# A change to a kernel

A Trainium2 kernel in raw Bass. Each change is traced through the code before it is run; then its result is given, and at the end why.

## The inputs

From the reference program:

~~~python
kernel_name = 'mk_sandwich_d1_jaxref_r8_7ae69b'
~~~

The reference program's inputs, by name, type and shape:

~~~text
L0_attn_x: float32 [2, 2048, 128]
L0_attn_qkv_w: float32 [128, 384]
L0_attn_qkv_b: float32 [384]
L0_attn_rq_w: float32 [128, 32]
L0_attn_rq_b: float32 [32]
L0_attn_rkv_w: float32 [128, 64]
L0_attn_rkv_b: float32 [64]
L0_attn_rout_w: float32 [32, 128]
L0_attn_rout_b: float32 [128]
L0_attn_out_w: float32 [128, 128]
L0_attn_out_b: float32 [128]
L0_attn_gl_w: float32 [8, 1]
L0_attn_gr_w: float32 [8, 1]
L0_ffn_W_router: float32 [128, 4]
L0_ffn_W1: float32 [4, 128, 512]
L0_ffn_b1: float32 [4, 512]
L0_ffn_Wo: float32 [512, 128]
L0_ffn_bo: float32 [128]
L0_ffn_ln_gamma: float32 [128]
L0_ffn_ln_beta: float32 [128]
~~~

## The kernel

This version passes the check below. Parts that the changes do not touch are left out, as marked.

~~~python
from contextlib import ExitStack
import concourse.bass as bass
from concourse import mybir
F32 = mybir.dt.float32
BF16 = mybir.dt.bfloat16
F32R = mybir.dt.float32r
ACT = mybir.ActivationFunctionType
ALU = mybir.AluOpType
AX = mybir.AxisListType
P = 128
B, S, D = 2, 2048, 128
T = B * S
NB = T // P
BB = S // P
H, HD = 16, 8
LH, LHD, LD = 4, 8, 32
NLAT = 64
LCH = S // NLAT
PC = P // LCH
E, I = 4, 512
IT = I // P
CH = 512
NCH = T // CH
CT = CH // P
RING = 8
OCT = NB // RING
LATW = PC * (RING - 1) + NLAT
SLOTS = H // 2
HALF_ROWS = P // 2
LC = 2
STORES = 16 * 3
LOADS = 13
RUNS = ((0, 3), (3, 2), (5, 1))
MROW = 6 * HD
KALL = MROW + 2
NEG = -float(2 ** 100)
SCALE = HD ** -0.5
HZ = HD + 1
# ... lines 39 to 45 stand in the diff
class Step:
    def __init__(self, i, k, period, count):
        self.i, self.k, self.period, self.count = i, k, period, count
    def __add__(self, d):
        return Step(self.i, self.k + d, self.period, self.count)
    def __sub__(self, d):
        return self + (-d)
    def mod(self, m):
        return self.k % m
    def times(self, a, b=0):
        if isinstance(self.i, int):
            return a * (self.period * self.i + self.k) + b
        return self.i * (a * self.period) + (a * self.k + b)
    def over(self, m, a=1, b=0):
        whole = a * (self.k // m) + b
        return whole if isinstance(self.i, int) else self.i * (a * self.period // m) + whole
    @property
    def live(self):
        return not isinstance(self.i, int) or 0 <= self.period * self.i + self.k < self.count
LAG = 5
class Signal:
    def __init__(self, sem, owner, per=1):
        self.sem, self.owner, self.per, self.credit = sem, owner, per, LAG * per
    def after(self, step, k=None):
        k = self.per if k is None else k
        if isinstance(step.i, int) and step.times(1) >= step.count:
            step, k = Step(0, step.count - 1, step.period, step.count), self.per
        value = step.times(self.per, k + self.credit)
        return max(value, 0) if isinstance(value, int) else value
def stand(eng, passed):
    eng.sem_inc(passed, 1)
def keep_warm(nc, bank, filler, count):
    for _ in range(count):
        nc.tensor.matmul(bank, filler[:, 0:P], filler[:], start=True, stop=True)
def open_signals(eng, name, signals):
    for sig in signals:
        if sig.owner == name:
            eng.sem_inc(sig.sem, sig.credit)
class Held:
    def __init__(self, sb, sb_attend):
        self.of_ffn(sb)
        self.of_attend(sb_attend)
    def of_attend(self, sb):
        self.wout = sb("wout", [D, D])
        self.bout = sb("bout", [P, D])
        self.minus1 = sb("minus1", [P, H])
        self.brout = sb("brout", [P, H, HZ])
        self.maskq = sb("maskq", [P, 2, 2 * P])
        self.maskk_f = sb("maskk_f", [P, 2 * P])
        self.maskk = sb("maskk", [P, 2, P], BF16)
        self.valid = sb("valid", [P, 2, OCT])
        early = sb("early", [P, 8 * CH])
        self.split = early[:, 0:6 * CH].bitcast(BF16).rearrange("p (u s a t) -> p u s a t", u=2, s=2, a=3)
        self.rqs = early[0:LD, 6 * CH:8 * CH].rearrange("p (u t) -> p u t", u=2)
        self.w1 = early[:, 0:E * I].rearrange("p (e i) -> p e i", e=E)
        self.sel_f = early[0:3 * E, E * I:E * I + E * P].rearrange("p (e q) -> p e q", e=E)
        self.b1f = early[0:3 * E, E * I + E * P:E * I + E * P + I]
        self.qst = sb("qst", [P, SLOTS, RING * P], BF16)
        self.kst = sb("kst", [P, SLOTS, RING * P], BF16)
        self.vst = sb("vst", [P, NB, H, VW])
        self.rqT = sb("rqT", [P, BB * P])
    def of_ffn(self, sb):
        self.wr = sb("wr", [D, E])
        self.w1hi = sb("w1hi", [D, E, I], F32R)
        self.w1lo = sb("w1lo", [D, E, I], F32R)
        self.wo = sb("wo", [P, IT, D])
        self.b1rest = sb("b1rest", [3 * E, I])
        self.b1rest2 = sb("b1rest2", [3 * E, I])
# ... lines 114 to 122 left out
class InputNorm:
    def __init__(self, nc, sb, sem, X, eps_col, mhalf):
        self.nc, self.X, self.eps_col, self.mhalf = nc, X, eps_col, mhalf
# ... lines 126 to 142 left out
    def deviations(self, pool, n):
        u = n.mod(2)
        pool.wait_ge(self.s_st.sem, self.s_st.after(n))
        self.nc.gpsimd.tensor_tensor(self.ve[:], self.mv[:, u, :, 1], self.eps_col[:], ALU.add)\
            .then_inc(self.s_rs.sem, 1)
        pool.wait_ge(self.s_rs.sem, self.s_rs.after(n, 1))
        self.nc.gpsimd.tensor_tensor(self.rstd[:, u], self.ve[:], self.mhalf[:], ALU.pow).then_inc(self.s_rs.sem, 1)
    def apply(self, dve, n):
        u = n.mod(2)
        dve.wait_ge(self.s_rs.sem, self.s_rs.after(n))
        for t in range(CT):
            last = self.nc.vector.tensor_scalar(self.xf[:, u, t], self.X[:, n.times(CT, t), :],
                                                self.mv[:, u, t, 0:1], self.rstd[:, u, t:t + 1],
                                                ALU.subtract, ALU.mult)
# ... lines 157 to 175 left out
def sandwich(nc, x, qkv_w, qkv_b, rq_w, rq_b, rkv_w, rkv_b, rout_w, rout_b, out_w, out_b, gl_w, gr_w,
             W_router, W1, b1, Wo, bo, ln_gamma, ln_beta,
             c_ident, c_maskq, c_maskk, c_valid, c_heads, c_latrow, c_latcol, c_inpool, c_sel, c_third, c_prio, out):
    with ExitStack() as ctx:
# ... lines 180 to 188 left out
        eps_col = sb("eps_col", [P, CT])
        eps12_col = sb("eps12_col", [P, CT])
        mhalf = sb("mhalf", [P, CT])
# ... lines 192 to 196 left out
        norm = InputNorm(nc, sb, lambda name: ctx.enter_context(nc.semaphore(name)), X, eps_col, mhalf)
# ... lines 198 to 200 left out
        held = Held(sb, lambda name, shape, dt=F32: until_attend.enter_context(nc.sbuf_tensor(name, shape, dt)))
# ... lines 202 to 209 left out
        for_attend += [(held.wout[32 * g:32 * g + 32], by_group[g]) for g in range(4)]
# ... lines 211 to 217 left out
        project(nc, x_dram, qkv_w, qkv_b, rq_w, rq_b, rkv_w, rkv_b, rout_w, rout_b, gl_w, gr_w, c_ident, c_inpool, c_heads, for_attend, held,
                ident, identb, filler, eps_col, eps12_col, mhalf, X, lat_k, lat_v, scratch, s_load, s_out)
        attend(nc, held, for_ffn, norm, ident, identb, filler, eps_col, mhalf, X, lat_k, lat_v, scratch, s_load, s_out)
        until_attend.close()
        ffn(nc, held, norm, ident, filler, eps_col, eps12_col, mhalf, X, out_dram)
def bcast_rows(ap):
    return ap.partition_broadcast(P)
def project(nc, x_dram, qkv_w, qkv_b, rq_w, rq_b, rkv_w, rkv_b, rout_w, rout_b, gl_w, gr_w, c_ident, c_inpool, c_heads, for_attend, held,
            ident, identb, filler, eps_col, eps12_col, mhalf, X, lat_k, lat_v, scratch, s_load, s_out):
    with ExitStack() as ctx:
# ... lines 228 to 366 left out
        def _(dve):
            open_signals(dve, "dve", signals)
            nc.vector.memset(filler[:], 1.0).then_inc(s_filler, 1)
            nc.vector.memset(eps_col[:], EPS).then_inc(s_consts, 1)
            nc.vector.memset(eps12_col[:], LN_EPS).then_inc(s_consts, 1)
            nc.vector.memset(mhalf[:], -0.5).then_inc(s_consts, 1)
# ... lines 373 to 387 left out
            def norm(c):
# ... lines 389 to 391 left out
                for t in range(CT):
                    last = nc.vector.tensor_scalar(xn[:, u, t, :], X[:, c.times(CT, t), :], mv[:, u, t, 0:1],
                                                   rstd[:, u, t:t + 1], ALU.subtract, ALU.mult)
                last.then_inc(s_xn.sem, 1)
            def evacuate(c):
                u = c.mod(2)
                for side, (bias, bank, ready) in enumerate(((bq, psQ, s_q), (bk, psK, s_k))):
                    dve.wait_ge(s_hi.sem, s_hi.after(c, side + 1))
                    dve.wait_ge(s_lo.sem, s_lo.after(c - 2, side + 1))
                    nc.vector.scalar_tensor_tensor(out=resid[:, u, side], in0=bank[:], scalar=bias[:, 0:1],
                                                   in1=split[:, u, side, 2 * side], op0=ALU.add,
                                                   op1=ALU.subtract).then_inc(s_res.sem, 1)
                dve.wait_ge(s_v.sem, s_v.after(c))
                nc.vector.tensor_tensor(
                    held.vst[:, c.times(CT):c.times(CT, CT), :, 0:HD], psV[:].rearrange("p (t h e) -> p t h e", t=CT, h=H),
                    bv[:].rearrange("p (h e) -> p h e", h=H).unsqueeze(1).broadcast_to([P, CT, H, HD]),
                    ALU.add).then_inc(s_vt.sem, 1)
                nc.vector.tensor_tensor(
                    held.vst[:, c.times(CT):c.times(CT, CT), :, HD], psW[:, 0:CT * H].rearrange("p (t h) -> p t h", t=CT),
                    bvg[:].unsqueeze(1).broadcast_to([P, CT, H]), ALU.add).then_inc(s_vt.sem, 1)
            def per_gate(tile, side):
                return glr[0:tile.shape[0], side].unsqueeze(1).broadcast_to([tile.shape[0], H, HD])
            def gate_of_values():
                dve.wait_ge(s_w, all_weights)
                for k, tile in enumerate((wqkv[:, 2 * D:3 * D], bv[:])):
                    nc.vector.tensor_tensor(by_gl[:, k], tile.rearrange("p (h e) -> p h e", h=H), per_gate(tile, 0),
                                            ALU.mult).then_inc(s_gl, 1)
                nc.vector.tensor_scalar(nbrq[:], brq[:], -SCALE, None, ALU.mult).then_inc(s_gl, 1)
                dve.wait_ge(s_gl, 2)
                for k, out in enumerate((wvg, bvg)):
                    nc.vector.tensor_reduce(out[:], by_gl[:, k], AX.X, ALU.add).then_inc(s_gl, 1)
                dve.wait_ge(s_gl, 5)
            def gate_of_remote():
                dve.wait_ge(s_later, 16 * len(later))
                for k, (tile, out) in enumerate(((wrout, routz), (brout_row, held.brout))):
                    rows = tile[:].rearrange("p (h e) -> p h e", h=H)
                    nc.vector.tensor_copy(out[:, :, 0:HD], rows)
                    nc.vector.scalar_tensor_tensor(out=by_gr[0:tile.shape[0], k], in0=rows, scalar=-1.0,
                                                   in1=per_gate(tile, 1), op0=ALU.mult, op1=ALU.mult).then_inc(s_gr, 1)
                dve.wait_ge(s_gr, 2)
                for k, out in enumerate((routz, held.brout)):
                    nc.vector.tensor_reduce(out[:, :, HD], by_gr[0:out.shape[0], k], AX.X, ALU.add).then_inc(s_gr, 1)
# ... lines 434 to 447 left out
            nc.vector.tensor_scalar(pooled[:], psL[:, 2 * P:2 * P + B * NLAT], 1.0 / LCH, None, ALU.mult).then_inc(s_latc, 1)
            dve.wait_ge(s_later, 16 * len(later))
            dve.wait_ge(s_lat, 2)
            nc.vector.tensor_scalar(rkT[:], psL[0:LD, 0:B * NLAT], brk[:, 0:1], None,
                                    ALU.add).then_inc(s_latc, 1)
            nc.vector.tensor_scalar(rvT[:], psL[0:LD, P:P + B * NLAT], brv[:, 0:1], None,
                                    ALU.add).then_inc(s_latc, 1)
# ... lines 455 to 458 left out
            for b in range(B):
                nc.vector.tensor_tensor(rv_half[:, b], per_head(rvT, b)[:, :, 0:HALF_LAT], rows[:, :, 0:HALF_LAT],
                                        ALU.mult)
                nc.vector.tensor_tensor(rv_bd[:, b], per_head(rvT, b), rows, ALU.mult).then_inc(s_latc, 1)
            for b in range(B):
                nc.vector.tensor_tensor(lat_k[0:LD, b].rearrange("r (h l) -> r h l", h=LH),
                                        per_head(rkT, b), rows, ALU.mult).then_inc(s_latc, 1)
# ... lines 466 to 469 left out
        def _(pool):
# ... lines 471 to 474 left out
            def deviations(c):
# ... lines 476 to 478 left out
                nc.gpsimd.tensor_tensor(var_eps[:, u], mv[:, u, :, 1], eps_col[:], ALU.add).then_inc(s_rstd.sem, 1)
                pool.wait_ge(s_rstd.sem, s_rstd.after(c, 1))
                nc.gpsimd.tensor_tensor(rstd[:, u], var_eps[:, u], mhalf[:], ALU.pow).then_inc(s_rstd.sem, 1)
# ... lines 482 to 494 left out
        def _(act):
# ... lines 496 to 499 left out
            nc.scalar.activation(warm[:], eps_col[:], ACT.Copy)
# ... lines 501 to 606 left out
def attend(nc, held, for_ffn, norm, ident, identb, filler, eps_col, mhalf, X, lat_k, lat_v, scratch, s_load, s_out):
    with ExitStack() as ctx:
# ... lines 609 to 618 left out
        wout, bout, brout, minus1 = held.wout, held.bout, held.brout, held.minus1
# ... lines 620 to 630 left out
        both = sb("both", [P, 4, 2, H, HZ])
# ... lines 632 to 643 left out
        mixedT = sb("mixedT", [P, P])
        y = sb("y", [P, 2, D])
        ystats = sb("ystats", [P, 6])
        ymv = sb("ymv", [P, 2, 2])
        yve = sb("yve", [P, 1])
        yrstd = sb("yrstd", [P, 1])
        ybias = sb("ybias", [P, 1])
# ... lines 651 to 656 left out
        psC = ps("psC", [P, 512])
        psRem = psC[:, 0:H * HZ]
# ... lines 659 to 676 left out
        s_sel = signal("s_sel", "pool", len(SELECTED))
# ... lines 678 to 681 left out
        s_local = signal("s_local", "dve")
# ... lines 683 to 696 left out
        s_mixTc = signal("s_mixTc", "act")
        s_proj = signal("s_proj", "pe")
        s_y = signal("s_y", "dve")
        s_ystats = signal("s_ystats", "dve", 2)
        s_yrstd = signal("s_yrstd", "pool", 3)
        s_yn = signal("s_yn", "act")
# ... lines 703 to 749 left out
        def _(pe):
# ... lines 751 to 759 left out
                    last = nc.tensor.matmul(bank[:, a], q, kst[rows, slot, ring(n - 1, 2)], start=True, stop=True)
                else:
                    nc.tensor.matmul(bank[:, a, 0:P], q, kst[rows, slot, ring(n - 1)], start=True, stop=True)
                    last = nc.tensor.matmul(bank[:, a, P:2 * P], q, kst[rows, slot, ring(n)], start=True, stop=True)
                if a == 1:
                    last.then_inc(s_S.sem, 1)
            def beside(bank, x, columns):
                rows = slice(x * HALF_ROWS, (x + 1) * HALF_ROWS)
                nc.tensor.matmul(bank[:, 0:columns], filler[rows, 0:P], filler[rows, 0:columns], start=True, stop=True)
            def sides_of(n):
                return (0, 1) if n.mod(BB) else (1,)
            def masked(n, g):
                return n.mod(BB) == 0 or g not in SELECTED
            def mask_t(n, g):
                sides = sides_of(n)
                pe.wait_ge(s_exp.sem, s_exp.after(n, g + 1 - 2))
                nc.tensor.matmul(psST[g % 2][:].rearrange("p a (s q) -> p a s q", s=2)[:, :, sides[0]:2], identb[:],
                                 maskk[:, sides[0]:2].unsqueeze(1).broadcast_to([P, 2, len(sides), P]),
                                 start=True, stop=False)
            def score_t(n, g, a):
                if a == 0 and not masked(n, g):
                    pe.wait_ge(s_exp.sem, s_exp.after(n, g + 1 - 2))
                unit = g ^ 1
                bank, slot = psST[g % 2], unit // 2 * 2 + a
                rows = slice(unit % 2 * HALF_ROWS, unit % 2 * HALF_ROWS + KALL)
                for side in sides_of(n):
                    last = nc.tensor.matmul(bank[:, a, side * P:(side + 1) * P],
                                            kst[rows, slot, ring(n - 1 + side)], qst[rows, slot, ring(n)],
                                            start=not masked(n, g),
                                            stop=(not masked(n, g) or (a == 1 and side == 1)))
                if a == 1:
                    last.then_inc(s_ST.sem, 1)
            def values(n, G):
                pe.wait_ge(s_exp.sem, s_exp.after(n, 2 * G + 2))
                cleared = [k + 1 for k, unit in enumerate(SELECTED) if unit // 2 == G]
                if cleared:
                    pe.wait_ge(s_sel.sem, s_sel.after(n, cleared[-1]))
                if G == 0:
                    pe.wait_ge(s_pvs.sem, s_pvs.after(n - 1))
                    if n.k == 0:
                        pe.wait_ge(s_consts, 1)
                sides = sides_of(n)
                for side in sides:
                    for t in range(4):
                        unit, a = 2 * G + t // 2, t % 2
                        last = nc.tensor.matmul(
                            psPV[32 * t:32 * t + VW, G * P:(G + 1) * P],
                            vst[:, n.k - 1 + side, SLOTS * (t // 2) + 2 * G + a, :],
                            probs[:, unit, (2 * a + side) * P:(2 * a + side + 1) * P],
                            start=(side == sides[0]), stop=(side == 1), skip_group_check=True)
                last.then_inc(s_pv.sem, 1)
            def emit(s):
                for g in range(UN):
                    if s.live and masked(s, g):
                        mask_t(s, g)
                    if (s + 2).live and g == 0 and (s + 2).mod(LC) == 0:
                        n = s + 2
                        pe.wait_ge(s_load[n.mod(RING) // LC], n.over(RING, 16 * LOADS, 16 * LOADS))
                    if s.live and g == 0:
                        pe.wait_ge(s_mrow[s.mod(2)], s.over(2, 2 * 16, 2 * 16))
                    if s.live and not (s + 2).live and g == 0:
                        pe.wait_ge(s_max.sem, s_max.after(step(0, NB - 1)))
                    for a in range(2):
                        if (s + 2).live:
                            score(s + 2, g, a)
                            if not s.live:
                                beside((psA, psC)[(g + 1) % 2], (g + 1) % 2, 2 * P)
                        if s.live:
# ... lines 828 to 833 stand in the diff
                        pe.wait_ge(s_mixTc.sem, s_mixTc.after(n - 2))
                        for f in range(lat_of(n) // HALF_LAT):
                            last = nc.tensor.transpose(psLP[:, f * P:(f + 1) * P],
                                                       lprob[:, f * P:(f + 1) * P], ident[:])
                        last.then_inc(s_lpT.sem, 1)
                    if g == 1 and (s - 1).live:
                        values(s - 1, 3)
                    if g == 2 and (s - 1).live:
                        n = s - 1
                        pe.wait_ge(s_lpTc.sem, s_lpTc.after(n))
                        pe.wait_ge(s_y.sem, s_y.after(n - 2))
                        parts = (0, 1) if lat_of(n) == NLAT else (2,)
                        for f, part in enumerate(parts):
                            last = nc.tensor.matmul(psRem, lprobT[:, f, :], lat_v[:, n.k // BB, part, :],
                                                    start=(f == 0), stop=(part == parts[-1]))
                        last.then_inc(s_rem.sem, 1)
                    if g == 2 and s.live:
                        pe.wait_ge(s_lexp.sem, s_lexp.after(s - 1))
                        stand(pe, s_pass_pe)
                        nc.tensor.matmul(psA[:, 0:LH * lat_of(s)], rqT[:, s.mod(BB) * P:(s.mod(BB) + 1) * P],
                                         lat_k[:, s.k // BB].rearrange("r (h l) -> r h l", h=LH)[:, :, 0:lat_of(s)],
                                         start=True, stop=True).then_inc(s_lsc.sem, 1)
                    if g == 3 and (s + 1).live:
                        n = s + 1
                        pe.wait_ge(s_neg.sem, s_neg.after(n))
                        pe.wait_ge(s_lpTc.sem, s_lpTc.after(s - 1))
                        nc.tensor.transpose(psM, mparts[:, n.mod(2)].rearrange("p x a h -> p (x a h)"),
                                            identb[:]).then_inc(s_mT.sem, 1)
                    if g == 3 and s.live:
                        values(s, 0)
                    if g == 4 and (s - 2).live:
                        n = s - 2
                        if not (s - 1).live:
                            keep_warm(nc, last_bank, filler, 15)
                        pe.wait_ge(s_mix.sem, s_mix.after(n))
                        if (s + 1).live:
                            pe.wait_ge(s_mTc.sem, s_mTc.after(s + 1))
                        nc.tensor.transpose(psMix, mixed[:], ident[:]).then_inc(s_mixT.sem, 1)
                    if g == 4 and (s - 1).live:
                        n = s - 1
                        pe.wait_ge(s_pvs.sem, s_pvs.after(n))
                        pe.wait_ge(s_remote.sem, s_remote.after(n))
                        for G in range(4):
                            last = nc.tensor.transpose(psC[:, G * P:(G + 1) * P],
                                                       pvs[:, n.mod(2), G * P:(G + 1) * P], ident[:])
# ... lines 879 to 890 stand in the diff
            keep_warm(nc, last_bank, filler, 11)
        @block.vector
        def _(dve):
            open_signals(dve, "dve", signals + norm.signals)
            def maximum(n, g, a):
                mask = maskq[:, 0 if n.mod(BB) else 1]
                if a == 0:
                    dve.wait_ge(s_S.sem, s_S.after(n, g + 1))
                    if g == 0:
                        dve.wait_ge(s_neg.sem, s_neg.after(n - 2))
                    stand(dve, s_pass_dve)
                h = 2 * g + a
                taken = nc.vector.tensor_tensor_reduce(added[:, 2 * (g % 2) + a], psS[g % 2][:, a], mask, 1.0, NEG * 4,
                                                       ALU.add, ALU.max, rowmax[:, n.mod(2), h:h + 1])
                if a == 1:
                    taken.then_inc(s_max.sem, 1)
            def prepare(k):
                b1f, b1hi, b1mid, b1rest, b1rest2 = held.b1f, held.b1hi, held.b1mid, held.b1rest, held.b1rest2
                if k == 0:
                    dve.wait_ge(s_ffn, 16 * len(for_ffn))
                    done = nc.vector.tensor_copy(b1hi[:], b1f[:])
                elif k < 9:
                    dve.wait_ge(s_b1, k)
                if k == 1:
                    done = nc.vector.tensor_tensor(b1rest[:], b1f[:], b1hi[:], ALU.subtract)
                elif k == 2:
                    done = nc.vector.tensor_copy(b1mid[:], b1rest[:])
                elif k == 3:
                    done = nc.vector.tensor_tensor(b1rest2[:], b1rest[:], b1mid[:], ALU.subtract)
                elif k == 4:
                    done = nc.vector.tensor_scalar(b1f[:], b1hi[:], held.third[:, 0:1], None, ALU.mult)
                elif k == 5:
                    done = nc.vector.tensor_scalar(b1rest[:], b1mid[:], held.third[:, 1:2], None, ALU.mult)
                elif k == 6:
                    done = nc.vector.tensor_scalar(b1hi[:], b1rest2[:], held.third[:, 2:3], None, ALU.mult)
                elif k == 7:
                    done = nc.vector.tensor_tensor(b1mid[:], b1rest[:], b1hi[:], ALU.add)
                elif k == 8:
                    done = nc.vector.tensor_tensor(held.b1p[:], b1f[:], b1mid[:], ALU.add)
                elif 9 <= k < 9 + E:
                    e = k - 9
                    dve.wait_ge(s_w1hi, e + 1)
                    done = nc.vector.tensor_tensor(held.w1lo[:, e], held.w1[:, e], held.w1hi[:, e].bitcast(F32),
                                                   ALU.subtract)
                if k < 9 + E:
                    done.then_inc(s_b1, 1)
            def emit(s):
                for g, a in ((g, a) for g in range(UN) for a in range(2)):
                    if (s + 2).live:
                        maximum(s + 2, g, a)
                    if (s.k, g, a) == (-1, UN - 1, 1):
                        nc.vector.memset(psPV[:], 0.0).then_inc(s_consts, 1)
                    if a == 0 and isinstance(s.i, int) and PREPARE <= s.k < PREPARE + 2:
                        prepare(UN * (s.k - PREPARE) + g)
                    if (g, a) == (1, 0) and isinstance(s.i, int) and s.k > NB:
                        norm.apply(dve, chunk(s.k - NB - 1))
# ... lines 947 to 953 stand in the diff
                        nc.vector.bn_aggr(ymv[:, n.mod(2)], ystats[:]).then_inc(s_ystats.sem, 1)
                    if (g, a) == (0, 0) and (s - 2).live:
                        n = s - 2
                        dve.wait_ge(s_ez.sem, s_ez.after(n))
                        nc.vector.tensor_scalar(ez1[:], ez[:], 1.0, None, ALU.add).then_inc(s_gate.sem, 1)
                    if (g, a) == (0, 1) and (s - 2).live:
                        n = s - 2
                        dve.wait_ge(s_gate.sem, s_gate.after(n, 1))
                        nc.vector.reciprocal(gate[:, n.mod(2)], ez1[:]).then_inc(s_gate.sem, 1)
                    if (g, a) == (3, 0) and (s - 1).live:
                        n = s - 1
                        dve.wait_ge(s_rem.sem, s_rem.after(n))
                        dve.wait_ge(s_mix.sem, s_mix.after(n - 4))
                        halves = "p (x g e) -> p g x e"
                        nc.vector.tensor_tensor(both[:, n.mod(4), 1].rearrange("p (g x a) e -> p g x (a e)", x=2, g=4),
                                                psRem.rearrange(halves, x=2, g=4),
                                                brout[:].rearrange("p h e -> p (h e)").rearrange(halves, x=2, g=4),
                                                ALU.add).then_inc(s_remote.sem, 1)
                    if (g, a) == (3, 1) and s.live:
                        dve.wait_ge(s_lsc.sem, s_lsc.after(s))
                        nc.vector.tensor_reduce(lmin[:, s.mod(2)], per_lat(psA, s), AX.X, ALU.min)\
                          .then_inc(s_lmin.sem, 1)
                    heads = psC[:].rearrange("p (h e) -> p h e", h=H)
                    if (g, a) == (4, 1) and (s - 1).live:
                        n = s - 1
                        dve.wait_ge(s_pvT.sem, s_pvT.after(n))
                        sums = heads[:, :, HZ:VW]
                        if n.mod(RING) == 0:
                            nc.vector.tensor_scalar(den[:].unsqueeze(2), sums, 1e-30, None, ALU.max)\
                              .then_inc(s_first, 1)
                            dve.wait_ge(s_first, n.over(RING, 2, 1))
                            nc.vector.reciprocal(den[:], den[:]).then_inc(s_first, 1)
                            dve.wait_ge(s_first, n.over(RING, 2, 2))
                            nc.vector.tensor_scalar(rden[:], den[:], valid[:, 0, bass.ds(n.over(RING), 1)],
                                                    None, ALU.mult).then_inc(s_den.sem, 1)
                        else:
                            nc.vector.reciprocal(rden[:].unsqueeze(2), sums).then_inc(s_den.sem, 1)
                    if (g, a) == (5, 0) and (s - 1).live:
                        n = s - 1
                        dve.wait_ge(s_den.sem, s_den.after(n))
                        nc.vector.tensor_tensor(both[:, n.mod(4), 0], heads[:, :, 0:HZ],
                                                rden[:].unsqueeze(2).broadcast_to([P, H, HZ]),
                                                ALU.mult).then_inc(s_local.sem, 1)
                    if (g, a) == (6, 0) and s.live:
                        dve.wait_ge(s_lexp.sem, s_lexp.after(s))
                        dve.wait_ge(s_lprob.sem, s_lprob.after(s - 1))
                        nc.vector.reciprocal(lrs[:], lsum[:]).then_inc(s_lrs.sem, 1)
                        if s.mod(RING) == 0:
# ... lines 1002 to 1014 stand in the diff
        @block.gpsimd
        def _(pool):
            open_signals(pool, "pool", signals + norm.signals)
            def select(n, g):
                if n.mod(BB) == 0:
                    pool.sem_inc(s_sel.sem, 1)
                    return
                pool.wait_ge(s_exp.sem, s_exp.after(n, g + 1))
                stand(pool, s_pass_pool)
                before, own = (probs[:, g ^ 1].rearrange("p (a side q) -> p a side q", a=2, side=2)[:, :, side]
                               for side in range(2))
                nc.gpsimd.affine_select(out=before, in_=before, compare_op=ALU.is_gt, fill=0.0, base=0,
                                        pattern=[[0, 2], [1 - P, P]], channel_multiplier=P)
                nc.gpsimd.affine_select(out=own, in_=own, compare_op=ALU.is_gt, fill=0.0, base=0,
                                        pattern=[[0, 2], [1, P]], channel_multiplier=-1).then_inc(s_sel.sem, 1)
            def emit(s):
                if (s + 1).live:
                    n = s + 1
                    u = n.mod(2)
                    pool.wait_ge(s_max.sem, s_max.after(n))
                    pool.wait_ge(s_mT.sem, s_mT.after(n - 2))
                    by_half = lambda t: t.rearrange("p (g x a) -> p x g a", x=2, a=2)
                    part = lambda k: mparts[:, u, :, k].rearrange("p x (g a) -> p x g a", a=2)
                    nc.gpsimd.tensor_tensor(part(0), by_half(rowmax[:, u]), by_half(minus1[:]), ALU.mult)\
                      .then_inc(s_neg.sem, 1)
                    pool.wait_ge(s_neg.sem, s_neg.after(n, 1))
                    nc.gpsimd.tensor_tensor(by_half(mrest[:]), by_half(rowmax[:, u]), part(0), ALU.add)\
                      .then_inc(s_neg.sem, 1)
                    pool.wait_ge(s_neg.sem, s_neg.after(n, 2))
                    nc.gpsimd.tensor_tensor(part(1), by_half(mrest[:]), by_half(minus1[:]), ALU.mult)\
# ... lines 1045 to 1061 stand in the diff
                    n = s - 2
                    u = n.mod(2)
                    rem = both[:, n.mod(4), 1, :, 0:HD]
                    pool.wait_ge(s_gate.sem, s_gate.after(n))
                    pool.wait_ge(s_diff.sem, s_diff.after(n))
                    nc.gpsimd.tensor_tensor(gdiff[:].rearrange("p (h e) -> p h e", h=H), diff[:, u, :, 0:HD],
                                            gate[:, u].unsqueeze(2).broadcast_to([P, H, HD]),
                                            ALU.mult).then_inc(s_mix.sem, 1)
                    pool.wait_ge(s_mix.sem, s_mix.after(n, 1))
                    pool.wait_ge(s_mixT.sem, s_mixT.after(n - 1))
                    nc.gpsimd.tensor_tensor(mixed[:].rearrange("p (h e) -> p h e", h=H),
                                            gdiff[:].rearrange("p (h e) -> p h e", h=H), rem,
# ... lines 1074 to 1079 stand in the diff
                    n = s - 1
                    pool.wait_ge(s_local.sem, s_local.after(n))
                    pool.wait_ge(s_remote.sem, s_remote.after(n))
                    pool.wait_ge(s_ez.sem, s_ez.after(n - 2))
                    nc.gpsimd.tensor_tensor(diff[:, n.mod(2)], both[:, n.mod(4), 0], both[:, n.mod(4), 1],
                                            ALU.subtract).then_inc(s_diff.sem, 1)
                if s.live:
                    pool.wait_ge(s_lrs.sem, s_lrs.after(s))
                    if s.mod(RING) == 0:
                        pool.wait_ge(s_lval, s.over(RING, 1, 1))
                    pool.wait_ge(s_lpT.sem, s_lpT.after(s - 1))
                    nc.gpsimd.tensor_tensor(per_lat(lprob, s), per_lat(lexp, s),
                                            lrs[:].unsqueeze(2).broadcast_to([P, LH, lat_of(s)]),
                                            ALU.mult).then_inc(s_lprob.sem, 1)
                    select(s, SELECTED[4])
                if (s - 3).live:
                    n = s - 3
                    pool.wait_ge(s_yn.sem, s_yn.after(n))
                    nc.gpsimd.tensor_tensor(X[:, n.times(1), :], X[:, n.times(1), :], yn[:],
                                            ALU.add).then_inc(s_x1.sem, 1)
            schedule(pool, emit)
        @block.scalar
        def _(act):
            open_signals(act, "act", signals)
            def emit(s):
                for g in range(UN):
                    if s.live:
                        act.wait_ge(s_ST.sem, s_ST.after(s, g + 1))
                        act.wait_ge(s_pv.sem, s_pv.after(s - 1, g // 2 + 1))
                        if s.mod(BB):
                            nc.scalar.activation(probs[:, g ^ 1], psST[g % 2][:].rearrange("p a c -> p (a c)"), ACT.Exp,
                                                 scale=SCALE).then_inc(s_exp.sem, 1)
                        else:
                            nc.scalar.activation(probs[:, g ^ 1].rearrange("p (a c) -> p a c", a=2)[:, :, P:2 * P],
                                                 psST[g % 2][:, :, P:2 * P], ACT.Exp,
                                                 scale=SCALE).then_inc(s_exp.sem, 1)
                    if g == 0 and (s - 1).live:
                        n = s - 1
                        act.wait_ge(s_lpT.sem, s_lpT.after(n))
                        act.wait_ge(s_rem.sem, s_rem.after(n - 1))
                        width = LH * lat_of(n)
                        nc.scalar.activation(lprobT[:].rearrange("p f q -> p (f q)")[:, 0:width], psLP[:, 0:width],
                                             ACT.Copy).then_inc(s_lpTc.sem, 1)
                    if g == 3 and (s + 1).live:
                        n = s + 1
                        act.wait_ge(s_mT.sem, s_mT.after(n))
                        nc.scalar.activation(mT[:, n.mod(2), :], psM, ACT.Copy).then_inc(s_mTc.sem, 1)
                    if g == 2 and (s - 1).live:
                        n = s - 1
                        act.wait_ge(s_pv.sem, s_pv.after(n))
                        act.wait_ge(s_pvT.sem, s_pvT.after(n - 2))
                        nc.scalar.activation(pvs[:, n.mod(2)], psPV[:], ACT.Copy).then_inc(s_pvs.sem, 1)
                    if g == 4 and (s - 2).live:
                        n = s - 2
                        act.wait_ge(s_mixT.sem, s_mixT.after(n))
                        act.wait_ge(s_proj.sem, s_proj.after(n - 1))
                        nc.scalar.activation(mixedT[:], psMix, ACT.Copy).then_inc(s_mixTc.sem, 1)
                    if g == 3 and isinstance(s.i, int) and 0 <= s.k - W1_FROM < E:
                        if s.k == W1_FROM:
                            act.wait_ge(s_ffn, 16 * len(for_ffn))
                            nc.scalar.activation(held.sel[:], held.sel_f[:], ACT.Copy)
                        e = s.k - W1_FROM
                        nc.scalar.activation(held.w1hi[:, e], held.w1[:, e], ACT.Copy).then_inc(s_w1hi, 1)
                    if g in (4, 5) and s.live:
                        if g == 4:
                            act.wait_ge(s_lmin.sem, s_lmin.after(s))
                            act.wait_ge(s_lprob.sem, s_lprob.after(s - 1))
                        for h in range(2 * (g - 4), 2 * (g - 4) + 2):
# ... lines 1148 to 1155 left out
                    if g == 6 and (s - 3).live:
                        n = s - 3
                        act.wait_ge(s_yrstd.sem, s_yrstd.after(n))
                        act.wait_ge(s_x1.sem, s_x1.after(n - 1))
                        nc.scalar.activation(yn[:], y[:, n.mod(2)], ACT.Identity, bias=ybias[:, 0:1],
                                             scale=yrstd[:, 0:1]).then_inc(s_yn.sem, 1)
            schedule(act, emit)
def ffn(nc, held, norm, ident, filler, eps_col, eps12_col, mhalf, X, out_dram):
    with ExitStack() as ctx:
# ... lines 1165 to 1225 left out
        s_y = signal("s_fy", "dve")
# ... lines 1227 to 1260 left out
        def _(pe):
# ... lines 1262 to 1280 left out
            def emit(c):
# ... lines 1282 to 1303 left out
                if (c - 1).live:
                    m = c - 1
                    pe.wait_ge(s_gelu.sem, s_gelu.after(m))
                    pe.wait_ge(s_y.sem, s_y.after(m - 1))
# ... lines 1308 to 1348 left out
        def _(dve):
# ... lines 1350 to 1357 left out
            def finish(n):
                u = n.mod(2)
                if not last_chunk(n):
                    dve.wait_ge(s_rs3.sem, s_rs3.after(n))
                    for t in range(CT):
                        last = nc.vector.tensor_scalar(y5[:, t], y4[:, u, t], mv3[:, u, t, 0:1],
                                                       rstd3[:, u, t:t + 1], ALU.subtract, ALU.mult)
# ... lines 1365 to 1367 left out
                    nc.vector.tensor_tensor(res[:, u], y5[:], X[:, bass.ds(n.times(CT), CT), :], ALU.add)\
# ... lines 1369 to 1377 left out
                for t in range(CT):
                    last = nc.vector.scalar_tensor_tensor(out=res[:, u, t], in0=y5[:, t],
                                                          scalar=rstd3[:, u, t:t + 1],
                                                          in1=X[:, n.times(CT, t), :], op0=ALU.mult, op1=ALU.add)
                last.then_inc(s_res.sem, 1)
            def emit(c):
                if (c + 2).live and c.live:
                    norm.statistics(dve, c + 2)
                if (c + 1).live:
# ... lines 1387 to 1395 left out
                    nc.vector.tensor_tensor(rank[:], iseq[:], prio[:].unsqueeze(1).broadcast_to([P, CT, E]),
                                            ALU.mult).then_inc(s_oh.sem, 1)
# ... lines 1398 to 1421 left out
                if (c - 1).live:
# ... lines 1423 to 1425 left out
                    nc.vector.tensor_tensor(y1[:], psY[:].rearrange("p (t d) -> p t d", t=CT), XF[:, n.mod(2)],
                                            ALU.add).then_inc(s_y.sem, 1)
                    dve.wait_ge(s_y.sem, s_y.after(n))
# ... lines 1429 to 1431 left out
                if (c + 1).live:
# ... lines 1433 to 1435 left out
                    for e in range(E):
# ... lines 1437 to 1439 left out
                        nc.vector.tensor_tensor(xehi[:, u, e], psE[e % 2][:], xfThi[:, u].bitcast(F32), ALU.mult)
                        nc.vector.tensor_tensor(xelo[:, u, e], psE[e % 2][:], xfTlo[:, u].bitcast(F32), ALU.mult)\
                          .then_inc(s_xe.sem, 1)
                if (c - 1).live and not last_chunk(c - 1):
# ... lines 1444 to 1446 left out
                    for t in range(CT):
                        last = nc.vector.tensor_scalar(y2[:, t], y1[:, t], mv2[:, n.mod(2), t, 0:1],
                                                       rstd2[:, n.mod(2), t:t + 1], ALU.subtract, ALU.mult)
                    last.then_inc(s_y2.sem, 1)
                if last_chunk(c - 1):
# ... lines 1452 to 1455 left out
                    for t in range(CT):
                        last = nc.vector.scalar_tensor_tensor(out=y2[:, t], in0=y1[:, t], scalar=mv2[:, u, t, 0:1],
                                                              in1=gamma[:], op0=ALU.subtract, op1=ALU.mult)
# ... lines 1459 to 1461 left out
                    for t in range(CT):
                        last = nc.vector.scalar_tensor_tensor(out=y4[:, u, t], in0=y2[:, t],
                                                              scalar=rstd2[:, u, t:t + 1], in1=beta[:],
                                                              op0=ALU.mult, op1=ALU.add)
# ... lines 1466 to 1468 left out
        def _(pool):
            open_signals(pool, "pool", signals)
            def deviations(sig, n, which, mv, eps, rstd):
                u = n.mod(2)
                nc.gpsimd.tensor_tensor(ve[:, which], mv[:, u, :, 1], eps[:], ALU.add).then_inc(sig.sem, 1)
                pool.wait_ge(sig.sem, sig.after(n, 1))
                nc.gpsimd.tensor_tensor(rstd[:, u], ve[:, which], mhalf[:], ALU.pow).then_inc(sig.sem, 1)
            def emit(c):
                if (c + 2).live and c.live:
                    norm.deviations(pool, c + 2)
                if (c + 1).live:
# ... lines 1480 to 1482 left out
                    pool.wait_ge(s_y.sem, s_y.after(n - 2))
                    nc.gpsimd.tensor_tensor(XF[:, u], xf[:, u], bob[:].unsqueeze(1).broadcast_to([P, CT, D]),
                                            ALU.add).then_inc(s_XF.sem, 1)
                if (c - 2).live:
                    n = c - 2
                    pool.wait_ge(s_st3.sem, s_st3.after(n))
                    deviations(s_rs3, n, 1, mv3, eps_col, rstd3)
# ... lines 1490 to 1493 left out
                if (c - 1).live and not last_chunk(c - 1):
                    n = c - 1
                    pool.wait_ge(s_y2.sem, s_y2.after(n))
                    nc.gpsimd.tensor_tensor(y3[:], y2[:], gamma[:].unsqueeze(1).broadcast_to([P, CT, D]),
                                            ALU.mult).then_inc(s_aff.sem, 1)
                    pool.wait_ge(s_aff.sem, s_aff.after(n, 1))
                    pool.wait_ge(s_res.sem, s_res.after(n - 2, 1))
                    nc.gpsimd.tensor_tensor(y4[:, n.mod(2)], y3[:], beta[:].unsqueeze(1).broadcast_to([P, CT, D]),
                                            ALU.add).then_inc(s_aff.sem, 1)
# ... lines 1503 to 1537 left out
    before = np.where((j >= i) & ~((i == 0) & (j == 0)), 0.0, NEG)
# ... lines 1539 to 1583 left out
~~~

## The check

Each version is built for the chip and then run in the instruction-level simulator with its race detector on. The run must end, and the outputs must be finite and agree with the reference within bounds. A version can fail by a data race, a semaphore race, a deadlock, NaN or inf, wrong values, a read of memory that it has not written, or a refusal by the build. The simulator fills memory that was never written with NaN and refuses most reads of bytes that still belong to an earlier tile.

## Change 1, to the kernel above

~~~diff
--- before.py
+++ after.py
@@ -39,7 +39,7 @@
 VW = HZ + 1
 HALF_LAT = NLAT // 2
 UN = H // 2
-SELECTED = (0, 2, 3, 4, 6)
+SELECTED = (0, 2, 4, 6, 7)
 PAIR_OF_ONES = 1.0 + 2.0 ** -9 - 2.0 ** -16
 EPS = 1e-5
 LN_EPS = 1e-12
@@ -828,6 +828,13 @@
                             if not (s + 2).live:
                                 beside(psS[g % 2][:].rearrange("p a k -> p (a k)"), g % 2, 2 * P)
                             score_t(s, g, a)
+                    if g == 0 and (s - 3).live:
+                        n = s - 3
+                        pe.wait_ge(s_mixTc.sem, s_mixTc.after(n))
+                        pe.wait_ge(s_local.sem, s_local.after(n + 1))
+                        pe.wait_ge(s_y.sem, s_y.after(n - 1))
+                        nc.tensor.matmul(psC[:, 0:D], mixedT[:], wout[:], start=True,
+                                         stop=True).then_inc(s_proj.sem, 1)
                     if g == 0 and (s - 1).live:
                         n = s - 1
                         pe.wait_ge(s_lprob.sem, s_lprob.after(n))
@@ -879,12 +886,6 @@
                         last.then_inc(s_pvT.sem, 1)
                     if g == 5 and s.live:
                         values(s, 1)
-                    if g == 6 and (s - 2).live:
-                        n = s - 2
-                        pe.wait_ge(s_mixTc.sem, s_mixTc.after(n))
-                        pe.wait_ge(s_local.sem, s_local.after(n + 1))
-                        nc.tensor.matmul(psC[:, 0:D], mixedT[:], wout[:], start=True,
-                                         stop=True).then_inc(s_proj.sem, 1)
                     if g == 7 and s.live:
                         values(s, 2)
             schedule(pe, emit)
@@ -947,7 +948,7 @@
                     if (g, a) == (1, 0) and isinstance(s.i, int) and NB <= s.k < NB + 2:
                         dve.wait_ge(s_x1.sem, s_x1.after(step(0, CT * (s.k - NB + 1) - 1)))
                         norm.statistics(dve, chunk(s.k - NB))
-                    if (g, a) == (0, 0) and (s - 3).live:
+                    if (g, a) == (2, 0) and (s - 3).live:
                         n = s - 3
                         dve.wait_ge(s_ystats.sem, s_ystats.after(n, 1))
                         stand(dve, s_pass_dve)
@@ -1002,13 +1003,13 @@
                             dve.wait_ge(s_lrs.sem, s_lrs.after(s))
                             nc.vector.tensor_scalar(lrs[:], lrs[:], valid[:, 1, bass.ds(s.over(RING), 1)],
                                                     None, ALU.mult).then_inc(s_lval, 1)
-                    if (g, a) == (7, 0) and (s - 2).live:
-                        n = s - 2
+                    if (g, a) == (1, 0) and (s - 3).live:
+                        n = s - 3
                         dve.wait_ge(s_proj.sem, s_proj.after(n))
                         dve.wait_ge(s_yn.sem, s_yn.after(n - 2))
                         nc.vector.tensor_tensor(y[:, n.mod(2)], psC[:, 0:D], bout[:], ALU.add).then_inc(s_y.sem, 1)
-                    if (g, a) == (7, 1) and (s - 2).live:
-                        n = s - 2
+                    if (g, a) == (1, 1) and (s - 3).live:
+                        n = s - 3
                         dve.wait_ge(s_y.sem, s_y.after(n))
                         nc.vector.bn_stats(ystats[:], y[:, n.mod(2)]).then_inc(s_ystats.sem, 1)
             schedule(dve, emit)
@@ -1045,17 +1046,6 @@
                       .then_inc(s_neg.sem, 1)
                 if isinstance(s.i, int) and s.k > NB:
                     norm.deviations(pool, chunk(s.k - NB - 1))
-                if (s - 3).live:
-                    n = s - 3
-                    pool.wait_ge(s_ystats.sem, s_ystats.after(n))
-                    pool.wait_ge(s_yn.sem, s_yn.after(n - 1))
-                    nc.gpsimd.tensor_tensor(yve[:], ymv[:, n.mod(2), 1:2], eps_col[:, 0:1],
-                                            ALU.add).then_inc(s_yrstd.sem, 1)
-                    pool.wait_ge(s_yrstd.sem, s_yrstd.after(n, 1))
-                    nc.gpsimd.tensor_tensor(yrstd[:], yve[:], mhalf[:, 0:1], ALU.pow).then_inc(s_yrstd.sem, 1)
-                    pool.wait_ge(s_yrstd.sem, s_yrstd.after(n, 2))
-                    nc.gpsimd.tensor_scalar(ybias[:], ymv[:, n.mod(2), 0:1], yrstd[:, 0:1], -1.0, ALU.mult,
-                                            ALU.mult).then_inc(s_yrstd.sem, 1)
                 if s.live:
                     select(s, SELECTED[0])
                 if (s - 2).live:
@@ -1074,6 +1064,18 @@
                                             ALU.add).then_inc(s_mix.sem, 1)
                 if s.live:
                     select(s, SELECTED[1])
+                if (s - 3).live:
+                    n = s - 3
+                    pool.wait_ge(s_ystats.sem, s_ystats.after(n))
+                    pool.wait_ge(s_yn.sem, s_yn.after(n - 1))
+                    nc.gpsimd.tensor_tensor(yve[:], ymv[:, n.mod(2), 1:2], eps_col[:, 0:1],
+                                            ALU.add).then_inc(s_yrstd.sem, 1)
+                    pool.wait_ge(s_yrstd.sem, s_yrstd.after(n, 1))
+                    nc.gpsimd.tensor_tensor(yrstd[:], yve[:], mhalf[:, 0:1], ALU.pow).then_inc(s_yrstd.sem, 1)
+                    pool.wait_ge(s_yrstd.sem, s_yrstd.after(n, 2))
+                    nc.gpsimd.tensor_scalar(ybias[:], ymv[:, n.mod(2), 0:1], yrstd[:, 0:1], -1.0, ALU.mult,
+                                            ALU.mult).then_inc(s_yrstd.sem, 1)
+                if s.live:
                     select(s, SELECTED[2])
                     select(s, SELECTED[3])
                 if (s - 1).live:
~~~

### Trace

1. Hunks in order.
 - `SELECTED` (0,2,3,4,6) → (0,2,4,6,7): affects `masked`, `select`, `cleared`, `s_sel`, `probs`, `psST`.
 - PE `proj`: from g 6 of step n+2 to g 0 of step n+3, with a new wait `s_y.after(n - 1)`; touches `psC[:, 0:D]`, `mixedT`, `s_proj`.
 - DVE `bn_aggr`: (0,0) → (2,0), same step; `ystats`, `ymv`.
 - DVE `y` and `bn_stats`: (7,0),(7,1) of step n+2 → (1,0),(1,1) of step n+3.
 - Pool `yrstd` chain: from before `select(s, SELECTED[0])` to after `SELECTED[1]`.

2. Selected counts. `s_sel` still has five increments per step. `cleared` gives G0: 1 (unit 0), G1: 2 (unit 2), G2: 3 (unit 4), G3: 5 (units 6, 7 at k + 1 = 4, 5). The affine selects act on `probs[:, g ^ 1]`, in the same pair as g, so each wait names the last select of its pair. Closed by `cleared[-1]`.

3. Masking. g = 1, 3, 5 now take `mask_t`; g = 0, 2, 4, 6, 7 start fresh. For g = 7, `score_t` has `start=not masked(n, g)` and waits `s_exp.after(n, 6)` at a == 0, which frees `psST[1]` from g = 5. For g = 3, `mask_t` waits `s_exp.after(n, 2)`. No unit is masked twice or left unmasked. On n.mod(BB) == 0 all g are masked by PE and pool only does `sem_inc`; at n = 16 the previous select is block 15's unit 7, followed by the neg chain, whose waits `s_neg.after(n, 1)` and `s_neg.after(n, 2)` are on later pool instructions. Each core runs its share of the Pool instructions in order, so the old select is finished when those counts arrive.

4. `probs` reuse. Act `exp(s+1, g)` waits `s_pv.after(s, g // 2 + 1)`, and the values matmul for that pair waited its selects. For g = 7: `values(s, 3)` waits `s_sel` 5. Closed.

5. `psC` over one middle cycle, s = 10. PE g 0: proj(7) writes after mixTc(7) (act step 9), local(8) (DVE step 9 (5,0)), y(6) (DVE step 9 (1,0)). DVE (1,0) reads for y(7) after proj(7). PE g 2: psRem for n = 9 waits `s_y.after(n - 2)` = y(7). DVE (3,0) reads it, and PE g 4 pvT waits `s_remote.after(9)`. DVE (4,1),(5,0) read `heads`; proj(8) at step 11 g 0 waits local(9). Every write to the bank follows the previous DVE read. The Trainium skill's "PSUM — Partial Sum Buffer" makes a bank shared by two engines at once an error, and these waits exclude it.

6. First trips: s = 3 gives n = 0; `s_y.after(-1)` is -1+1+5 = 5, the credit from `open_signals`. proj(0) waits local(1), made at DVE step 2. psRem at step 1 waits y(-2), step 2 y(-1), both credited; step 3 waits y(0), just after proj(0). Closed.

7. Last trips: s = 34 (NB = 32), n = 31. `s_local.after(32)` clamps to block 31. `s_y.after(30)` comes from DVE step 33 (1,0). Does `schedule` reach step 34 on PE? Its body is left out, but pool, act and DVE already had `(s - 3).live` blocks through the same function, and block 31's X update needs step 34. `last_bank` is also unseen; in the passing code `keep_warm` at step 33 g 4 follows proj(30) on PE with no wait on y(30), so a `last_bank` in psC would already have collided there. The new placement adds no other reader to another bank.

8. `psMix` and `mixedT`. The removed g 6 block waited mixTc(n). The next `psMix` write, mixT(n+1), is at step n+3 g 4; proj(n) at step n+3 g 0 carries the wait before it. lpT at g 0 waits `s_mixTc.after(n - 2)`, block s-3, as before. Act overwrites `mixedT` after `s_proj.after(n - 1)`, on PE at g 0 of the same step, before mixT at g 4. No cycle.

9. `y`, `ystats`, `ymv`. y(n) waits yn(n-2), act step n+1, past. bn_stats raises `s_ystats` to 2n+1 over credit, and bn_aggr at (2,0) waits that and gives 2n+2. ymv(n+2) overwrites ymv(n): y(n+2), earlier on DVE, waited yn(n), which waited all three yrstd increments, hence pool's reads. bn_stats(n+1) overwrites `ystats` after aggr(n): DVE waits `s_y` for y(n+1) right before it, and y(n+1) comes after aggr(n) on DVE. Closed.

10. DVE against PE in step s. DVE (1,0) needs S(s+2, 2) from PE g 1 and proj(s-3) from PE g 0. PE g 1 needs `values(s - 1, 3)`: `s_sel` 5 of s-1, from pool step s-1. PE g 2 needs y(s-3), which needs nothing from PE past g 1. No cycle.

11. Pool order in step s: neg, select 0, mix(s-2), select 2 (exp 3, act g 2), yrstd (DVE (2,0)), select 4 (exp 5), select 6 (exp 7, act g 6), diff(s-1), lprob(s), select 7 (exp 8, act g 7), x1. PE g 3 needs sel 1; g 5 sel 2; g 7 sel 3. Sel 2 needs mixT(s-3), PE step s-1; sel 3 needs exp 5 and ystats(s-3), both earlier. Act g 6 exp comes before its yn wait, and yrstd comes before select 4. Closed for these.

12. Does select 6, now ahead of diff(s-1), close a cycle? Act must reach g 6 before diff(s-1) can issue. Visible act work up to there waits, among others, lmin(s) (DVE (3,1)), lprob(s-1), mixT(s-2), pv(s-1): none of these needs diff(s-1) or lprob(s). DVE up to (5,0) does not need diff(s-1) either; gate at (0,0) uses ez(s-2). The ez activation, which presumably reads diff, lies in lines left out. If it stood at g 5 of step s for s-1, act and pool would block; at g 6 or 7 it follows exp 7 and is safe, and select 7 comes after diff. Its g is not printed. Since diff(s-1) follows local(s-1) at DVE (5,0), a place at g 6 or later fits its data, but this stays open.

13. Select 7 waits exp 8, needing ST(s, 8) from PE g 7. PE g 7 needs nothing of pool after select 4. lprob(s) precedes select 7 and is first used by PE at step s+1. Closed.

14. Tail. DVE step 33 (1,0) `norm.apply` waits pool deviations at the head of pool step 33; pool step 32 before it needs DVE only up to step 32's (6,0). At step 34 pool step 33 needs DVE 33 (2,0), past. Statistics at step 33 wait x1(7), old. Closed.

15. Weighing. Data order on `psC`, `psMix`, `ymv` and `probs` closes in printed lines. The riskiest new access is proj's write of `psC[:, 0:D]` at g 0, closed by `pe.wait_ge(s_local.sem, s_local.after(n + 1))` and `s_y.after(n - 1)`. The remaining risk is a deadlock through the unseen ez placement. The forecast is a pass.

Verdict before the run: it passes the check (chance of passing: 80 in 100).

### Result

The version passed the check. It also gave the right result on a Trainium2 chip.

## Why change 1 passed

A near version failed with a data race:

~~~text
PsumBankConflict: PSUM bank conflict (core 0): PE WRITE(psC) and the earlier DVE READ(psC) both use PSUM bank 7, partitions 0-31, and nothing orders them: the earlier instruction is DVE instruction #1544 and engine PE is only synchronized with DVE instructions through #1531.
Prior Instruction I-7585 : DVE TensorTensor wait:S[s_yn]>=34 out=[dt.float32@y_set:[[256, 128], [1, 128]]] in=[dt.float32@psC_set:[[512, 128], [1, 128]], dt.float32@bout_set:[[128, 128], [1, 128]]] op=AluOpType.add  update:S[s_y]++1
[cut]
~~~

From that version to this one:

~~~diff
--- before.py
+++ after.py
@@ -833,4 +833,5 @@
                         pe.wait_ge(s_mixTc.sem, s_mixTc.after(n))
                         pe.wait_ge(s_local.sem, s_local.after(n + 1))
+                        pe.wait_ge(s_y.sem, s_y.after(n - 1))
                         nc.tensor.matmul(psC[:, 0:D], mixedT[:], wout[:], start=True,
                                          stop=True).then_inc(s_proj.sem, 1)
~~~

The place that could break is the projection's write to `psC[:, 0:D]` for the last block, n = 31, at g 0 of step 34. Both it and the bias add now run in step n+3.

In a middle trip `s_local.after(n + 1)` already covers the bank. `s_local` for block n+1 is raised at DVE (5,0) of step n+2. DVE reads `psC` for y(n-1) at (1,0) of that same step.

At n = 31 the wait for block 32 is clamped by `after` to block 31, raised at step 32 (5,0). The read for y(30) comes later, at step 33 (1,0). Only `pe.wait_ge(s_y.sem, s_y.after(n - 1))` then orders PE behind it.

The near version lacks exactly that line. Its message names a DVE read with `S[s_yn]>=34`; `s_yn.after(n - 2)` is n + 4, so n = 30. That PE's instruction is proj(31) is likely, since the message does not print it. Bank 7 is the conflict.

The rule, that PE and DVE may not be in one bank and quadrant unordered, stands in both the message and the PSUM skill page. The old placement read y(n-1) at DVE (7,0) of step n+1. For n = 31 that is step 32 (7,0), after local(31) at (5,0), so the clamped wait did not cover it there either. It was covered through `s_mixTc`: mix(31) waits `s_gate.after(n)`, and DVE makes that gate at step 33 (0,1), after the read. In the new placement the read at step 33 (1,0) comes after that gate, so this path no longer covers it.

The trace in hindsight. The forecast was right. Steps 5 and 7 decided it: step 7 saw that `s_local.after(32)` "clamps to block 31" and that y(30) comes from step 33 (1,0). It did not say that the new `s_y` wait is then the sole protection, nor that `s_local` suffices in the middle.

Two side claims are false. Step 3 says "block 15's unit 7": select 7 edits `probs[:, g ^ 1]`, unit 6. Step 14 says pool step 32 needs DVE up to "step 32's (6,0)": with NB = 32 that block is not live, and the furthest wait is local(31), at (5,0). Neither changes the outcome.

Steps 7 and 12 left `schedule`, `last_bank` and the ez placement open. The pass shows that none of them fails here.

To carry over. When a PSUM write and its reader move to a later pipeline step, run the last block by hand with the clamp in `after`: a wait on block n+1 that covers every middle trip can fall short at the end.
